# A change to a kernel

A Trainium2 kernel in raw Bass. Each change is traced through the code before it is run; then its result is given, and at the end why.

## The inputs

From the reference program:

~~~python
kernel_name = 'mk_vit_tower_postln_d2_tok_img768_r4_66b065'
~~~

The reference program's inputs, by name, type and shape:

~~~text
x: float32 [32, 3, 84, 84]
L0_tok_conv_w: float32 [192, 3, 16, 16]
L0_tok_conv_b: float32 [192]
L0_tok_pos_table: float32 [1024, 192]
L0_attn_Wq: float32 [192, 48]
L0_attn_Wkv: float32 [192, 384]
L0_attn_Wproj: float32 [192, 192]
L0_attn_bproj: float32 [192]
L0_ffn_Wg: float32 [192, 8]
L0_ffn_W1: float32 [8, 192, 768]
L0_ffn_b1: float32 [8, 768]
L0_ffn_W2: float32 [8, 768, 192]
L0_ffn_b2: float32 [8, 192]
L1_attn_Wq: float32 [192, 384]
L1_attn_Wk: float32 [192, 384]
L1_attn_Wv: float32 [192, 192]
L1_attn_lambda_p: float32 [12, 1, 1]
L1_attn_Wo: float32 [192, 192]
L1_attn_bo: float32 [192]
L1_ffn_Wg: float32 [8, 192]
L1_ffn_bg: float32 [8]
L1_ffn_Wqkv: float32 [576, 192]
L1_ffn_bqkv: float32 [576]
L1_ffn_Wproj: float32 [192, 192]
L1_ffn_bproj: float32 [192]
L1_ffn_A: float32 [8, 16, 192]
L1_ffn_ba: float32 [8, 16]
L1_ffn_Bm: float32 [8, 576, 16]
L1_ffn_bb: float32 [8, 576]
~~~

## The kernel

This version passes the check below. Parts that the changes do not touch are left out, as marked.

~~~python
from contextlib import ExitStack
import concourse.bass as bass
from concourse import mybir
F32 = mybir.dt.float32
F32R = mybir.dt.float32r
I32 = mybir.dt.int32
ALU = mybir.AluOpType
ACT = mybir.ActivationFunctionType
AX = mybir.AxisListType
B, CIN, IMG, PATCH = 32, 3, 84, 16
SIDE = 32
NB = IMG // PATCH
N = NB * NB
T = B * N
C = 192
CA, CB = 128, C - 128
KP = CIN * PATCH * PATCH
KCH = KP // 128
TT = (T + 127) // 128
TP = TT * 128
PAIRS = (TT + 1) // 2
IG = 4
G = B // IG
GT = IG * N
HALF = T // 2
EPS = 1e-5
E, HID = 8, 768
HC = HID // 128
TOPK = 2
PICKS = TOPK * TT
NBLK = (TOPK * T - E) // 128 + E
NDYN = NBLK - E
THR = (T - 1) // 128
WBUF, XBUF, YBUF = 4, 4, 3
TAILR = 80
WCOLS = HID + HC * C
H0, D0 = 8, 24
HG0 = H0 // 2
CH = HG0 * D0
KV = 2 * 128 + C
H1, D1 = 12, 16
HQ = 4
R = 16
ADAPT = 2.0
CONSTS = [("ident", 128), ("mask1", HQ), ("expert_rows", 128), ("iota8", E)]
MOEC = [("tri", 128), ("every", 128), ("iota128", 128), ("thr", THR), ("before", (E + 1) * E * THR), ("over", E),
# ... lines 47 to 52 left out
def rows(t):
    return min(128, T - 128 * t)
def view(ap, dims):
    return bass.AP(tensor=ap.tensor, offset=ap.offset, ap=[list(ap.ap[0])] + [list(d) for d in dims])
def build(nc, io):
    with ExitStack() as ctx:
        def sb(name, shape, dt=F32, scope=ctx):
            return scope.enter_context(nc.sbuf_tensor(name, shape, dt))
        def sem(name):
            return ctx.enter_context(nc.semaphore(name))
        ps = ctx.enter_context(nc.psum_tensor("ps", [128, 8, 512], F32))
# ... lines 64 to 66 left out
        def col(pack, cols, name, r0=0, r1=None):
            at = 0
            for n, width in cols:
                if n == name:
                    return pack[r0:r1 if r1 else pack.shape[0], at:at + width]
                at += width
            raise KeyError(name)
        ident = col(consts, CONSTS, "ident")
        head_mask1 = col(consts, CONSTS, "mask1")
        expert_rows = col(consts, CONSTS, "expert_rows", 0, 104)
        iota8 = col(consts, CONSTS, "iota8")
        moec = sb("moec", [128, sum(w for _, w in MOEC)])
        tri, every, iota128 = (col(moec, MOEC, n) for n in ("tri", "every", "iota128"))
        thresholds, before, over_base = (col(moec, MOEC, n) for n in ("thr", "before", "over"))
        iota_blk, ids, spare_row = (col(moec, MOEC, n) for n in ("iota_blk", "ids", "spare_row"))
        wkv0a, wkv0b = col(w0a, W0A, "wkv0"), col(w0b, W0B, "wkv0")
# ... lines 83 to 89 left out
        wo1a, wo1b = col(w1a, W1A, "wo1"), col(w1b, W1B, "wo1", 0, CB + 1)
        lam_raw = col(w1a, W1A, "lam")
        wg2b = col(w1b, W1B, "wg2", 0, CB + 1)
        wa2a, wa2b = col(w1a, W1A, "wa2"), col(w1b, W1B, "wa2", 0, CB + 1)
        wqkva, wqkvb = col(w1a, W1A, "wqkv"), col(w1b, W1B, "wqkv")
        wbm = col(w1a, W1A, "wbm")
        at_v = sum(w for _, w in W1A[:6]) + 2 * C
        wvg2a = w1a[:, at_v:at_v + C + E]
        wp2a, wp2b = col(w1a, W1A, "wp2"), col(w1b, W1B, "wp2", 0, CB + 1)
        lam_exp = sb("lam_exp", [128, H1])
        lam = sb("lam", [128, 2, 3, HQ])
        neg_half = sb("neg_half", [128, TT])
        x_tok = sb("x_tok", [128, TT, C])
        h_tok = sb("h_tok", [128, TT, C])
        stats = sb("stats", [128, TT, 6])
        mv = sb("mv", [128, TT, 2])
        veps = sb("veps", [128, TT])
        rstd = sb("rstd", [128, TT])
        xa = sb("xa", [CA, TP])
        xb = sb("xb", [CB + 1, TP])
        xpa = sb("xpa", [CA, 32 * B])
        xpb = sb("xpb", [104, 32 * B])
        gate_w = sb("gate_w", [128, 8, G, E])
        gate_s = sb("gate_s", [128, 6, G])
        gates = sb("gates", [128, G, E])
# ... lines 115 to 123 left out
        a0T = sb("a0T", [128, 16, 128], scope=early)
        early.close()
        late = ExitStack()
        v_bd = sb("v_bd", [128, B, 3, 64], scope=late)
        p1 = sb("p1", [128, 2, 3, HQ, 32], scope=late)
        ob = sb("ob", [CB + 1, T], scope=late)
        hwT = sb("hwT", [128, 32 * B], scope=late)
        with ExitStack() as moe:
            sb("below_wqk", [128, 2624], scope=moe)
            wqk_hi = sb("wqk_hi", [128, 4 * C], F32R, scope=moe)
            wqk_lo = sb("wqk_lo", [128, 4 * C], F32R, scope=moe)
            wqk_tail = sb("wqk_tail", [128, 4 * C], F32R, scope=moe)
        s1 = sb("s1", [128, 2, 24, N], scope=late)
        e1 = sb("e1", [128, 2, 24, N], scope=late)
        st1 = sb("st1", [128, 2, 4, 24], scope=late)
        p1T = sb("p1T", [128, 2, 3, 128], scope=late)
        oa = sb("oa", [CA, T], scope=late)
        sb("beside_wqk", [128, 4 * C], scope=late)
        qT = sb("qT", [128, 3, T + 8], scope=late)
        late.close()
        sb("region_one", [128, 16120])
        ffn = ExitStack()
        w1t = sb("w1t", [128, WBUF, WCOLS], scope=ffn)
        w1u = sb("w1u", [TAILR, WBUF, HID], scope=ffn)
        with ExitStack() as first:
            pat = sb("pat", [128, KCH, T + C], scope=first)
            pos_sel = sb("pos_sel", [N + 1, C + T], scope=first)
            posb, sel = pos_sel[:, 0:C], pos_sel[:, C:]
        over_cmp = sb("over_cmp", [128, E * THR], scope=ffn)
# ... lines 153 to 157 left out
        pick_at = sb("pick_at", [128, 2, PICKS], scope=ffn)
        slots = sb("slots", [128, 3, PICKS], I32, scope=ffn)
        in_row = sb("in_row", [128, PICKS, 128], F32R, scope=ffn)
        in_blk = sb("in_blk", [128, PICKS, NBLK], scope=ffn)
# ... lines 162 to 217 left out
        picks_ready, ranks_ready = sem("picks_ready"), sem("ranks_ready")
        onehot_ready, ids_ready = sem("onehot_ready"), sem("ids_ready")
        from_ready, to_ready, expert_ready = sem("from_ready"), sem("to_ready"), sem("expert_ready")
        blk_gate_ready, slot_gate_ready, slot_gate_done = sem("blk_gate_ready"), sem("slot_gate_ready"), sem("slot_gate_done")
        xs_turned, xg_done = sem("xs_turned"), sem("xg_done")
        z_ready, hid_done = sem("z_ready"), sem("hid_done")
        y_ready, ys_done, b2_done = sem("y_ready"), sem("ys_done"), sem("b2_done")
        y2_half = sem("y2_half")
        wqk_cast, wqk_split = sem("wqk_cast"), sem("wqk_split")
        lam_ready = sem("lam_ready")
        v_ready, v_act, v_dve = sem("v_ready"), sem("v_act"), sem("v_dve")
        qk_ready, qk_act, qk_dve = sem("qk_ready"), sem("qk_act"), sem("qk_dve")
        s1_ready, s1_shifted, s1_exp = sem("s1_ready"), sem("s1_shifted"), sem("s1_exp")
        p1_ready, p1T_ready, p1T_done = sem("p1_ready"), sem("p1T_ready"), sem("p1T_done")
        o1_ready, o1_done = sem("o1_ready"), sem("o1_done")
        ce_ready, ha_ready, ha_done, hw_done = sem("ce_ready"), sem("ha_ready"), sem("ha_done"), sem("hw_done")
        def wait(eng, s, value):
            if not isinstance(value, int) or value > 0:
                eng.wait_ge(s, value)
        def tok_bank(first, t):
            return ps[0:rows(t), first + t // 2, (t % 2) * C:(t % 2) * C + C]
        def spread(dst, src, j):
            whole = 512 // N
            cut = 512 - whole * N
            if j == 0:
                return [(view(dst[:, 0:1], [[32, whole], [1, N]]), view(src[:, 0:1], [[N, whole], [1, N]])),
                        (dst[:, 32 * whole:32 * whole + cut], src[:, whole * N:512])]
            rest = N - cut
            return [(dst[:, 32 * whole + cut:32 * whole + N], src[:, 0:rest]),
                    (view(dst[:, 32 * (whole + 1):32 * (whole + 1) + 1], [[32, B - whole - 1], [1, N]]),
                     view(src[:, rest:rest + 1], [[N, B - whole - 1], [1, N]]))]
        def dense(x):
            return x.rearrange("p (b n) -> p b n", n=N)
        def unpadded(x):
            return view(x[:, 0:1], [[32, B], [1, N]])
        QK_ORDER = [("q", 0), ("k", 0), ("q", 1), ("k", 1), ("k", 2), ("q", 2)]
        def adapted(n):
            return view(hwT[:, 512 * n:512 * n + 1], [[32, B // 2], [1, N]])
        def z_bank(j):
            return 2 * (j % 2)
        XT_BANK, Y_BANK = [4, 5], [6, 7]
        B2_AFTER = {1 + p: p for p in range(PAIRS)}
        def y_uses(j):
            return j + sum(b < j for b in B2_AFTER)
        Y_ENDS = {y_uses(j): (ys_done, j + 1) for j in range(NBLK)} | {y_uses(j) + 1: (b2_done, p + 1) for j, p in B2_AFTER.items()}
        def queries_out(quad):
            par, a = quad // 2, quad % 2
            r = slice(32 * quad, 32 * quad + 32)
            return (q0[r, par, a, :, :].rearrange("p (n b) t -> p n b t", n=2),
                    view(ps[r, 4, N * par:N * par + 1], [[512, 2], [2 * N, B // 4], [1, N]]))
        def heads_out(h, r):
            return (s0[32 * h:32 * h + 32, r % 2].rearrange("p (j i) e -> p j i e", i=IG),
                    view(ps[32 * h:32 * h + 32, 0, D0 * h:D0 * h + 1], [[CH, 4], [512, IG], [1, D0]]))
# ... lines 271 to 286 left out
        def _(sp):
            def load(dst, src, s):
                sp.dma_start(dst, src).then_inc(s, 16)
                return 16
            for k in range(KCH):
# ... lines 292 to 297 left out
            def load_block(j, e):
                b = j % WBUF
                if j >= WBUF:
                    sp.wait_ge(y_ready, y_uses(j - WBUF) + 1)
                load(w1t[:, b, :], io["wt"][e], w_in[b])
                load(w1u[:, b, :], io["wu"][e], w_in[b])
# ... lines 304 to 330 left out
        def _(pool):
            count = {}
            def fill(ap, value, s):
                pool.memset(ap, value).then_inc(s, 1)
                count[s] = count.get(s, 0) + 1
                pool.wait_ge(s, count[s])
# ... lines 337 to 346 left out
            def rsqrt(layer):
                for pair in range(PAIRS):
                    ts = slice(2 * pair, min(2 * pair + 2, TT))
                    pool.wait_ge(veps_ready, PAIRS * layer + pair + 1)
                    pool.tensor_tensor(rstd[:, ts], veps[:, ts], neg_half[:, ts], ALU.pow).then_inc(rstd_ready, 1)
                    pool.wait_ge(rstd_ready, PAIRS * layer + pair + 1)
# ... lines 353 to 360 left out
            pool.wait_ge(wqk_cast, 2)
            pool.tensor_tensor(wqk_lo[:, :], wqk1a, wqk_hi[:, :].bitcast(F32), ALU.subtract).then_inc(wqk_split, 1)
            pool.wait_ge(wqk_split, 1)
            pool.tensor_tensor(wqk_tail[CB:128, :], wqk1b, wqk_tail[0:CB, :].bitcast(F32), ALU.subtract).then_inc(wqk_split, 1)
            pool.wait_ge(wqk_split, 2)
            def gather(j):
                b = j % XBUF
                if j >= XBUF:
                    pool.wait_ge(xs_turned, j - XBUF + 1)
                pool.indirect_dma_start(xs[:, b, :], None, io["x_rows"], bass.IndirectOffsetOnAxis(from_row[:, j:j + 1], 0)).then_inc(gathered[b], 16)
            def scatter(j):
                b = j % YBUF
                pool.wait_ge(ys_done, j + 1)
                pool.indirect_dma_start(io["y_rows"], bass.IndirectOffsetOnAxis(to_row[:, j:j + 1], 0), ys[:, b, :], None).then_inc(scattered[b], 16)
# ... lines 375 to 392 left out
        PREP = 10
        PROJ_BANKS = [6, 7, 6, 7]
        def last_group(t):
            return (128 * t + rows(t) - 1) // GT
        @block.tensor
        def _(pe):
            def keep_busy(bank, n, width=128):
                for _ in range(n):
                    pe.matmul(ps[:, bank, 0:width], ident, w1a[:, 0:width] if width > 128 else ident, start=True, stop=True)
            def to_channels(layer, first):
                spare = {0: None, 1: [7] * 4, 2: [3, 3, 3, 0], 3: [4] * 4}[layer]
                for t in range(TT):
                    n = rows(t)
                    at = 128 * (t % 4)
                    if layer and t % 2 == 0:
                        keep_busy(spare[t // 2], 2)
                    if layer:
                        pe.wait_ge(x_ready, (layer - 1) * TT + t + 1)
                    else:
                        pe.wait_ge([x0_dve, x0_act][(t // 2) % 2], t // 4 + 1)
                    pe.transpose(ps[:, first + t // 4, at:at + n], x_tok[0:n, t, 0:CA], ident[0:n, 0:n])
                    pe.transpose(ps[:, first + 2 + t // 4, at:at + n], x_tok[0:n, t, CB:C], ident[0:n, 0:n]).then_inc(xT_ready, 1)
            def padded(x, g):
                return x[:, 128 * g:128 * g + 128]
            def half_of(x, n):
                return view(x[:, 32 * (B // 2) * n:32 * (B // 2) * n + 1], [[32, B // 2], [1, N]])
# ... lines 419 to 424 left out
            for t in range(TT):
                pe.matmul(tok_bank(0, t), sel[:, 128 * t:128 * t + rows(t)], posb,
                          start=False, stop=True, skip_group_check=True).then_inc(conv_done, 1)
            to_channels(0, 4)
            pe.wait_ge(w0_in, 32)
# ... lines 430 to 442 left out
            def turn_a0(r):
                pe.wait_ge(a0_ready, r + 1)
                wait(pe, a0T_done, r - 1)
                for j in range(4):
                    mm = pe.transpose(ps[:, 4 + r % 2, 128 * j:128 * j + 128],
                                      a0[:, r % 2, j // 2, 2 * (j % 2):2 * (j % 2) + 2, :, :], ident)
                mm.then_inc(a0T_ready, 1)
            def keys_by_values(r):
                wait(pe, s0_act, r)
                wait(pe, s0_dve, r)
                for gg in range(2):
                    g = 2 * r + gg
                    for a in range(2):
                        at = CH * (2 * gg + a)
                        for i in range(IG):
                            image = slice(32 * i, 32 * i + N)
                            mm = pe.matmul(ps[:, i, at:at + CH], kv0[image, g, 128 * a:128 * a + 128],
                                           kv0[image, g, 256 + CH * a:256 + CH * a + CH], start=True, stop=True)
                mm.then_inc(s0_ready, 1)
# ... lines 462 to 483 left out
            def project_bias(ts):
                for t in ts:
                    pe.matmul(tok_bank(2, t), xb[CB:CB + 1, 0:rows(t)], bp0, start=(t % 2 == 0), stop=False, skip_group_check=True)
# ... lines 487 to 504 left out
            for t in range(TT):
                if t in (0, 4):
                    pe.wait_ge(xa_done, 3 if t == 0 else 4)
                    pe.wait_ge(xb_done, 3 if t == 0 else 4)
                cols = slice(128 * t, 128 * t + 128)
                pe.matmul(ps[:, 4, E * t:E * t + E], xa[:, cols], wg0a, start=True, stop=False)
                mm = pe.matmul(ps[:, 4, E * t:E * t + E], xb[:, cols], wg0b, start=False, stop=True)
            mm.then_inc(logits_ready, 1)
            def split_product(banks, w_hi, w_lo, w_tail):
                halves = [(ps[:, banks + n, 0:HALF], slice(n * HALF, (n + 1) * HALF)) for n in range(2)]
                for out, tok in halves:
                    pe.matmul(out, w_hi, x_hi[:, tok], start=True, stop=False)
                    pe.matmul(out, w_hi, x_lo[:, tok], start=False, stop=False)
                    pe.matmul(out, w_lo, x_hi[:, tok], start=False, stop=False)
                    pe.matmul(out, w_tail, xt_hi[:, tok], start=False, stop=False)
                for out, tok in halves:
                    mm = pe.matmul(out, w_tail[0:CB + 1], xt_lo[:, tok], start=False, stop=True)
                return mm
            pe.wait_ge(moec_in, 16)
            pe.wait_ge(picks_ready, 1)
            M = lambda t, n: gate_w[0:n, 6, t, :]
# ... lines 526 to 549 left out
            def turn_rows(j):
                pe.wait_ge(gathered[j % XBUF], 16 * (j // XBUF + 1))
                wait(pe, xg_done, 2 * (j - 1))
                bank = XT_BANK[j % 2]
                pe.transpose(ps[:, bank, 0:128], xs[:, j % XBUF, 0:CA], ident)
                pe.transpose(ps[:, bank, 128:256], xs[:, j % XBUF, CB:C], ident).then_inc(xs_turned, 1)
            def block_in(j):
                b = j % WBUF
                pe.wait_ge(xg_done, 2 * (j + 1))
                pe.wait_ge(w_in[b], 32 * (j // WBUF + 1))
                if j == 0:
                    pe.wait_ge(gT_done, 1)
                wait(pe, hid_done, j - 1)
                for k in range(HC):
                    out = ps[:, z_bank(j) + k // 4, 128 * (k % 4):128 * (k % 4) + 128]
                    pe.matmul(out, w1t[:, b, 128 * k:128 * k + 128], xga[:, j % 2, :], start=True, stop=False)
                    mm = pe.matmul(out, w1u[0:CB + 1, b, 128 * k:128 * k + 128], xgb[:, j % 2, :], start=False, stop=True)
                mm.then_inc(z_ready, 1)
            def block_out(j):
                b, use = j % WBUF, y_uses(j)
                pe.wait_ge(hid_done, j + 1)
                if j == 0:
                    pe.wait_ge(to_ready, 1)
                    pe.wait_ge(slot_gate_done, 1)
                if use >= 2:
                    pe.wait_ge(*Y_ENDS[use - 2])
                for k in range(HC):
                    mm = pe.matmul(ps[:, Y_BANK[use % 2], 0:C], hid[:, j % 2, 128 * k:128 * k + 128], w1t[:, b, HID + C * k:HID + C * k + C],
                                   start=(k == 0), stop=(k == HC - 1))
                mm.then_inc(y_ready, 1)
            def bias_out(p, use):
                pe.wait_ge(*Y_ENDS[use - 2])
                for t in range(2 * p, min(2 * p + 2, TT)):
                    mm = pe.matmul(ps[0:rows(t), Y_BANK[use % 2], C * (t % 2):C * (t % 2) + C], gatesT[:, 128 * t:128 * t + rows(t)], b2r,
                                   start=(t % 2 == 0), stop=True, skip_group_check=True)
                mm.then_inc(y_ready, 1)
# ... lines 586 to 596 left out
            def values(gs, terms, start, stop):
                for g in gs:
                    for n, (x, w) in enumerate(terms):
                        mm = pe.matmul(ps[:, 4 + g // 2, 256 * (g % 2):256 * (g % 2) + C], padded(x, g), w,
                                       start=(start and n == 0 and g % 2 == 0), stop=(stop and n == len(terms) - 1), skip_group_check=True)
                return mm
            def query_or_key(n_job, m, terms, start, stop):
                for n in range(2):
                    for j, (w, x) in enumerate(terms):
                        mm = pe.matmul(ps[0:m, 2 * (n_job % 2) + n, 0:HALF], w, half_of(x, n),
                                       start=(start and j == 0), stop=(stop and j == len(terms) - 1))
                return mm
            def attention(call, slots, wa, wb):
                pe.wait_ge(qk_act, QK_JOBS[call])
                pe.wait_ge(qk_dve, QK_JOBS[call])
                pe.wait_ge(v_act, call + 1)
                pe.wait_ge(v_dve, call + 1)
                def scores(g):
                    for bank, slot, row, stack in slots:
                        for i in range(IG):
                            tok = GT * g + N * i
                            keys = k_bd[row:row + 64, stack, :, tok:tok + N]
                            mm = pe.matmul(ps[32 * i:32 * i + 32, 2 * (g % 2) + bank, 4 * N * slot:4 * N * slot + 4 * N],
                                           qT[row:row + 64, stack, tok:tok + 32], keys, start=True, stop=True)
                    mm.then_inc(s1_ready, 1)
                def turn(g):
                    n = G * call + g
                    pe.wait_ge(p1_ready, n + 1)
                    if g >= 1:
                        pe.wait_ge(p1T_done, n)
                    for b in range(3):
                        mm = pe.transpose(ps[:, 4, 128 * b:128 * b + 128], p1[:, g % 2, b, :, :], ident[:, :])
                    mm.then_inc(p1T_ready, 1)
                def times_v(g):
                    n = G * call + g
                    pe.wait_ge(p1T_done, n + 1)
                    if g >= 1:
                        pe.wait_ge(o1_done, n)
                    for b in range(3):
                        for i in range(IG):
                            rr = 64 * (b % 2)
                            col = (128 if b == 2 else 0) + N * i
                            mm = pe.matmul(ps[rr:rr + 64, 5, col:col + N], v_bd[:, IG * g + i, b, :],
                                           p1T[:, g % 2, b, 32 * i:32 * i + N], start=True, stop=True)
                    mm.then_inc(o1_ready, 1)
                def project(t):
                    pe.wait_ge(o1_done, G * call + last_group(t) + 1)
                    if t >= 4 and t % 2 == 0:
                        pe.wait_ge(summed, PAIRS * (2 + call) + t // 2 - 1)
                    cols = slice(128 * t, 128 * t + rows(t))
                    out = ps[0:rows(t), PROJ_BANKS[t // 2], (t % 2) * C:(t % 2) * C + C]
                    pe.matmul(out, oa[:, cols], wa, start=True, stop=False)
                    pe.matmul(out, ob[:, cols], wb, start=False, stop=True).then_inc(proj_ready, 1)
                for step in range(G + 3):
                    if 2 <= step < G + 2:
                        pe.wait_ge(s1_shifted, G * call + step - 1)
                    if 0 < step < G + 2:
                        keep_busy(2 * (step % 2), 2, 384)
                    if step < G:
                        scores(step)
                    if 2 <= step <= G + 1:
                        turn(step - 2)
                    if step >= 3:
                        times_v(step - 3)
                    for t in range(TT):
                        if last_group(t) + 4 == step:
                            project(t)
                for t in range(TT):
                    if last_group(t) + 4 > G + 2:
                        project(t)
            QK_JOBS = [6, 9]
            to_channels(2, 4)
            pe.wait_ge(xa_done, 6)
            pe.wait_ge(xb_done, 6)
            pe.wait_ge(summed, 8)
            pe.wait_ge(wlate_in, 32)
            pe.wait_ge(vbd_zero, 8)
            values(range(G), [(xpa, wv1a), (xpb[0:CB + 1], wv1b)], True, True).then_inc(v_ready, 1)
            pe.wait_ge(wqk_split, 2)
            pe.wait_ge(x_split, 2)
            pe.wait_ge(x_twice, 1)
            for n_job, (kind, stack) in enumerate(QK_ORDER):
                at = (2 * C if kind == "k" else 0) + 128 * stack
                cols = slice(at, at + 128)
                if n_job >= 2:
# ... lines 682 to 689 left out
            def at_group(g, c0, c1):
                return ps[:, 4 + g // 2, 256 * (g % 2) + c0:256 * (g % 2) + c1]
            for g in range(G):
                pe.matmul(at_group(g, 0, C + E), padded(xpa, g), wvg2a, start=(g % 2 == 0), stop=False, skip_group_check=True)
                mm = pe.matmul(at_group(g, C, C + E), padded(xpb[0:CB + 1], g), wg2b, start=False, stop=True, skip_group_check=True)
            mm.then_inc(logits_ready, 1)
            for n in range(2):
# ... lines 697 to 699 left out
            def first_term(n_job):
                c0, m = jobs[n_job]
                query_or_key(n_job, m, [(wqkva[:, c0:c0 + m], xpa)], True, False)
            def second_term(n_job):
                c0, m = jobs[n_job]
                query_or_key(n_job, m, [(wqkvb[:, c0:c0 + m], xpb)], False, False)
            def last_term(n_job):
                c0, m = jobs[n_job]
                query_or_key(n_job, m, [(wbm[:, c0:c0 + m], hwT)], False, True).then_inc(qk_ready, 1)
# ... lines 709 to 733 left out
        def _(act):
            def copy(out, in_):
                return act.activation(out, in_, ACT.Copy)
            def channels_out(layer, first):
                for j in range(2):
                    act.wait_ge(xT_ready, layer * TT + (4 if j == 0 else TT))
                    n = 512 if j == 0 else T - 512
                    outs = spread(xpa, ps[:, first + j, :], j) if layer != 1 else []
                    if layer == 1:
                        outs.append((xa[:, 512 * j:512 * j + n], ps[:, first + j, 0:n]))
                    for out, in_ in outs:
                        ins = copy(out, in_)
                    ins.then_inc(xa_done, 1)
            act.wait_ge(conv_done, 4)
            copy(x_tok[:, 2:4, :], ps[:, 1, 0:2 * C]).then_inc(x0_act, 1)
# ... lines 749 to 756 left out
            for quad in (0, 2):
                ins = copy(*queries_out(quad))
            ins.then_inc(q0_act, 1)
            def a0T_out(r):
                act.wait_ge(a0T_ready, r + 1)
                copy(a0T[:, 4 * r:4 * r + 4, :], ps[:, 4 + r % 2, :]).then_inc(a0T_done, 1)
            for r in range(4):
                act.wait_ge(s0_ready, r + 1)
                for h in (2, 3):
                    ins = copy(*heads_out(h, r))
                ins.then_inc(s0_act, 1)
                if r >= 2:
                    a0T_out(r - 2)
                act.wait_ge(s0_shifted, r + 1)
                act.activation(e0[:, r % 2], s0[:, r % 2], ACT.Exp, scale=D0 ** -0.5).then_inc(s0_exp, 1)
            for half in range(2):
                act.wait_ge(o0_ready, half + 1)
                for out, in_ in reorder(2, half) + reorder(3, half):
                    ins = copy(out, in_)
                ins.then_inc(o0_act, 1)
                if half == 0:
                    a0T_out(2)
                    a0T_out(3)
            channels_out(1, 0)
            def gate_exp(n, tiles):
                act.wait_ge(shift_ready, n + 1)
                act.activation(gate_w[:, 2, 0:tiles], gate_w[:, 1, 0:tiles], ACT.Exp).then_inc(gexp_ready, 1)
            gate_exp(0, TT)
            act.wait_ge(wlate_in, 32)
            copy(wqk_hi[:, :], wqk1a).then_inc(wqk_cast, 1)
            copy(wqk_tail[0:CB, :], wqk1b).then_inc(wqk_cast, 1)
            act.wait_ge(gT_ready, 1)
            copy(gatesT[:, 0:512], ps[0:E, 0, 0:512])
            copy(gatesT[:, 512:T], ps[0:E, 1, 0:T - 512]).then_inc(gT_done, 1)
            for j in range(NBLK):
                act.wait_ge(z_ready, j + 1)
                if j >= 2:
                    act.wait_ge(y_ready, y_uses(j - 2) + 1)
                z = view(ps[:, z_bank(j), 0:1], [[1, HID]])
                act.activation(hid[:, j % 2, :], z, ACT.Relu).then_inc(hid_done, 1)
            act.wait_ge(wlate_in, 32)
            act.activation(lam_exp[:, :], lam_raw[:, :], ACT.Exp).then_inc(lam_ready, 1)
            channels_out(2, 4)
            act.wait_ge(xa_done, 6)
            copy(dense(x_hi[:, :]), unpadded(xpa)).then_inc(x_cast, 1)
            def attention(call, kinds, exps):
                def values_out():
                    act.wait_ge(v_ready, call + 1)
                    for i in (2, 3):
                        for h in range(HQ):
                            src = view(ps[32 * i:32 * i + 32, 4, 16 * h:16 * h + 1], [[256, G], [64, 3], [1, 16]])
                            dst = view(v_bd[32 * h:32 * h + 32, i, 0, 16 * h:16 * h + 1], [[IG * C, G], [64, 3], [1, 16]])
                            mm = copy(dst, src)
                    mm.then_inc(v_act, 1)
                for n_job, (kind, stack, m) in enumerate(kinds):
                    if n_job == call:
                        values_out()
                    act.wait_ge(qk_ready, (6 if call else 0) + n_job + 1)
                    src = ps[0:m, 2 * (n_job % 2) + 1, 0:HALF]
                    if kind == "kq":
                        copy(qT[0:m, stack, HALF:T], ps[m:2 * m, 2 * (n_job % 2) + 1, 0:HALF])
                    if kind == "q":
                        copy(qT[0:m, stack, HALF:T], src).then_inc(qk_act, 1)
                    else:
                        for h in range(HQ):
                            mm = act.activation(k_bd[0:m, stack, h, HALF:T], src, ACT.Copy, scale=head_mask1[0:m, h:h + 1])
                        mm.then_inc(qk_act, 1)
                def p1T_out(g):
                    act.wait_ge(p1T_ready, G * call + g + 1)
                    if g >= 2 or call:
                        act.wait_ge(o1_ready, G * call + g - 1)
                    copy(p1T[:, g % 2, :, :], ps[:, 4, 0:384]).then_inc(p1T_done, 1)
                def o_out(g):
                    act.wait_ge(o1_ready, G * call + g + 1)
                    copy(oa[:, GT * g:GT * g + GT], ps[:, 5, 0:GT])
                    copy(ob[0:CB, GT * g:GT * g + GT], ps[0:CB, 5, 128:128 + GT]).then_inc(o1_done, 1)
                for step in range(G + 3):
                    if step < G:
                        act.wait_ge(s1_shifted, G * call + step + 1)
                        act.activation(e1[:, step % 2, 0:exps], s1[:, step % 2, 0:exps], ACT.Exp, scale=D1 ** -0.5).then_inc(s1_exp, 1)
                    if 2 <= step <= G + 1:
                        p1T_out(step - 2)
                    if step >= 3:
                        o_out(step - 3)
            attention(0, [(x, s, 128) for x, s in QK_ORDER], 24)
            channels_out(3, 0)
            gate_exp(1, G)
            for n in range(2):
                act.wait_ge(ha_ready, n + 1)
                copy(adapted(n), ps[:, 2 + n, 0:HALF].rearrange("p (b n) -> p b n", n=N)).then_inc(ha_done, 1)
            act.wait_ge(gT_ready, 2)
            copy(xpb[96:104, 0:512], ps[0:E, 2, :]).then_inc(gT_done, 1)
            attention(1, [("q", 0, 128), ("k", 0, 128), ("kq", 1, 64)], 12)
        @block.vector
        def _(dve):
            links = [0]
            def link(ins):
                links[0] += 1
                ins.then_inc(dve_chain, 1)
                dve.wait_ge(dve_chain, links[0])
            def over(ap, n):
                return bass.AP(tensor=ap.tensor, offset=ap.offset, ap=[list(d) for d in ap.ap] + [[0, n]])
            dve.wait_ge(conv_done, 2)
            dve.tensor_copy(x_tok[:, 0:2, :], ps[:, 0, 0:2 * C]).then_inc(x0_dve, 1)
            dve.wait_ge(conv_done, 6)
            dve.tensor_copy(x_tok[:, 4:6, :], ps[:, 2, 0:2 * C]).then_inc(x0_dve, 1)
            def channels_out(layer, first):
                for j in range(2):
                    dve.wait_ge(xT_ready, layer * TT + (4 if j == 0 else TT))
                    n = 512 if j == 0 else T - 512
                    outs = spread(xpb[0:CB], ps[CB:128, first + 2 + j, :], j)
                    for out, in_ in outs:
                        ins = dve.tensor_copy(out, in_)
                    ins.then_inc(xb_done, 1)
            dve.wait_ge(pool_set, PREP)
            channels_out(0, 4)
# ... lines 873 to 876 left out
            for quad in (1, 3):
                ins = dve.tensor_copy(*queries_out(quad))
            ins.then_inc(q0_dve, 1)
            def shift0(r):
                dve.wait_ge(s0_ready, r + 1)
                for h in (0, 1):
                    ins = dve.tensor_copy(*heads_out(h, r))
                ins.then_inc(s0_dve, 1)
                dve.wait_ge(s0_dve, r + 1)
                dve.wait_ge(s0_act, r + 1)
                link(dve.tensor_reduce(st0[:, 0, :], s0[:, r % 2], AX.X, ALU.max))
                dve.tensor_tensor(s0[:, r % 2], s0[:, r % 2], over(st0[:, 0, :], D0), ALU.subtract).then_inc(s0_shifted, 1)
            def norm0(r):
                dve.wait_ge(s0_exp, r + 1)
                link(dve.tensor_reduce(st0[:, 1, :], e0[:, r % 2], AX.X, ALU.add))
                link(dve.reciprocal(st0[:, 2, :], st0[:, 1, :]))
                wait(dve, a0T_ready, r - 1)
                for gg in range(2):
                    part = e0[:, r % 2].rearrange("p (g a i) e -> p g i a e", i=IG, g=2)[:, gg]
                    inv = st0[:, 2, :].rearrange("p (g a i) -> p g i a", i=IG, g=2)[:, gg]
                    ins = dve.tensor_tensor(a0[:, r % 2, gg, :, :, 0:D0], part, over(inv, D0), ALU.mult)
                ins.then_inc(a0_ready, 1)
            for r in range(5):
                if r < 4:
# ... lines 901 to 903 left out
            def split_w1(e):
                dve.wait_ge(w1_cast, 2 * (e + 1))
                j = e % 2
                dve.tensor_tensor(w1_lo[:, j, :], w1_raw[:, 0, :], w1_hi[:, j, :].bitcast(F32), ALU.subtract).then_inc(w1_split, 1)
                low = w1_tail[CB:128, j, :]
                dve.tensor_tensor(low, w1_raw[CB:128, 1, :], low.bitcast(F32), ALU.subtract).then_inc(w1_split, 1)
            def split_w2(e):
                dve.wait_ge(w2_cast, 2 * (e + 1))
                j = e % 2
                dve.tensor_tensor(w2_lo[:, j], w2_raw[:, :, 0:CA], w2_hi[:, j].bitcast(F32), ALU.subtract).then_inc(w2_split, 1)
                dve.tensor_tensor(w2_tail[:, j, :, CB:2 * CB], w2_raw[:, :, CA:C], w2_tail[:, j, :, 0:CB].bitcast(F32), ALU.subtract).then_inc(w2_split, 1)
            for half in range(2):
                dve.wait_ge(o0_ready, half + 1)
                for out, in_ in reorder(0, half) + reorder(1, half):
                    ins = dve.tensor_copy(out, in_)
                ins.then_inc(o0_dve, 1)
            def stats_of(layer, pair, first, res):
                t0, t1 = 2 * pair, min(2 * pair + 2, TT)
                n = rows(t0)
# ... lines 923 to 939 left out
            def normalized(layer, pair):
                dve.wait_ge(rstd_ready, PAIRS * layer + pair + 1)
                for t in range(2 * pair, min(2 * pair + 2, TT)):
                    n = rows(t)
                    dve.tensor_scalar(x_tok[0:n, t, :], h_tok[0:n, t, :], mv[0:n, t, 0:1], rstd[0:n, t:t + 1],
                                      ALU.subtract, ALU.mult).then_inc(x_ready, 1)
            def layernorm(layer, banks, res):
                for pair in range(PAIRS):
                    stats_of(layer, pair, banks[pair], res)
                    if pair >= 1:
                        normalized(layer, pair - 1)
                normalized(layer, PAIRS - 1)
            layernorm(0, [2, 3, 4, 5], x_tok)
            halves = [slice(0, 512), slice(512, T)]
            for j, cols in enumerate(halves):
                dve.wait_ge(xT_ready, TT + (4 if j == 0 else TT))
                dve.tensor_copy(xb[0:CB, cols], ps[CB:128, 2 + j, 0:cols.stop - cols.start]).then_inc(xb_done, 1)
            def gating(n, factor, src):
                tiles = src.ap[-2][1] if len(src.ap) == 3 else src.ap[1][1] * src.ap[2][1]
                W = lambda k: gate_w[:, k, 0:tiles, :]
                S = lambda k: gate_s[:, k, 0:tiles]
                grid = view(iota8[:, 0:1], [[0, tiles], [1, E]])
                dve.wait_ge(logits_ready, n + 1)
                dve.tensor_copy(W(0), src).then_inc(logits_read, 1)
                dve.wait_ge(logits_read, n + 1)
                link(dve.tensor_reduce(S(0), W(0), AX.X, ALU.max))
                dve.tensor_tensor(W(1), W(0), over(S(0), E), ALU.subtract).then_inc(shift_ready, 1)
                for pick in range(2):
                    src, top, hot = W(0) if pick == 0 else W(5), S(pick), W(3 + pick)
# ... lines 969 to 1003 left out
            dve.tensor_tensor(blk_ids[:, :, :, :], over(in_blk[:, :, :], 2), view(ids, [[2, PICKS], [0, NBLK], [1, 2]]), ALU.mult)
            dve.tensor_tensor(in_row[:, :, :], over(slots[:, 1, :], 128), view(iota128, [[0, PICKS], [1, 128]]), ALU.is_equal).then_inc(onehot_ready, 1)
            link(dve.tensor_tensor(picked[:, :, :, :], hot, view(gates[:, 0, 0:1], [[0, TOPK], [1, TT * E]]).rearrange("p k (t e) -> p k t e", e=E), ALU.mult))
            link(dve.tensor_reduce(pick_at[:, 1, :].rearrange("p (k t) -> p k t", k=TOPK), picked[:, :, :, :], AX.X, ALU.add))
            dve.tensor_tensor(blk_gate[:, :, :], in_blk[:, :, :], over(pick_at[:, 1, :], NBLK), ALU.mult).then_inc(blk_gate_ready, 1)
            dve.wait_ge(ids_ready, 1)
            found = ps[:, 6, 0:2 * NBLK].rearrange("p (b v) -> p b v", v=2)
# ... lines 1011 to 1020 left out
            def turned(j):
                dve.wait_ge(xs_turned, j + 1)
                wait(dve, z_ready, j - 1)
                bank = XT_BANK[j % 2]
                dve.tensor_copy(xga[:, j % 2, :], ps[:, bank, 0:128]).then_inc(xg_done, 1)
                dve.tensor_copy(xgb[0:CB, j % 2, :], ps[CB:128, bank, 128:256]).then_inc(xg_done, 1)
            turned(0)
            turned(1)
# ... lines 1029 to 1046 left out
            link(dve.tensor_copy(dense(xt_hi[0:CB, :]), unpadded(xpb[0:CB, :])))
            dve.tensor_tensor(dense(xt_lo[0:CB, :]), unpadded(xpb[0:CB, :]), dense(xt_hi[0:CB, :].bitcast(F32)), ALU.subtract).then_inc(x_split, 1)
            dve.wait_ge(x_cast, 1)
            dve.tensor_tensor(dense(x_lo[:, :]), unpadded(xpa), dense(x_hi[:, :].bitcast(F32)), ALU.subtract).then_inc(x_split, 1)
            dve.wait_ge(lam_ready, 1)
            dve.wait_ge(vbd_zero, 8)
            for bank, slot, h in ((0, 1, 0), (1, 1, 4), (1, 2, 8)):
                link(dve.tensor_scalar(lam[:, bank, slot, :], lam_exp[:, h:h + HQ], -1.0, None, ALU.mult))
            def attention(call, kinds, two_sets):
                def values_out():
                    dve.wait_ge(v_ready, call + 1)
                    for i in (0, 1):
                        for h in range(HQ):
                            src = view(ps[32 * i:32 * i + 32, 4, 16 * h:16 * h + 1], [[256, G], [64, 3], [1, 16]])
                            dst = view(v_bd[32 * h:32 * h + 32, i, 0, 16 * h:16 * h + 1], [[IG * C, G], [64, 3], [1, 16]])
                            ins = dve.tensor_copy(dst, src)
                    ins.then_inc(v_dve, 1)
                for n_job, (kind, stack, m) in enumerate(kinds):
                    if n_job == call:
                        values_out()
                    dve.wait_ge(qk_ready, (6 if call else 0) + n_job + 1)
                    src = ps[0:m, 2 * (n_job % 2), 0:HALF]
                    if kind == "kq":
                        dve.tensor_copy(qT[0:m, stack, 0:HALF], ps[m:2 * m, 2 * (n_job % 2), 0:HALF])
                    if kind == "q":
                        dve.tensor_copy(qT[0:m, stack, 0:HALF], src).then_inc(qk_dve, 1)
                    else:
                        dve.tensor_tensor(k_bd[0:m, stack, :, 0:HALF], view(src, [[0, HQ], [1, HALF]]),
                                          over(head_mask1[0:m, :], HALF), ALU.mult).then_inc(qk_dve, 1)
                def shift(g):
                    n = G * call + g
                    dve.wait_ge(s1_ready, n + 1)
                    first = 2 * (g % 2)
                    if two_sets:
                        parts = [(0, 24, view(ps[:, first, 0:1], [[512, 2], [N, 12], [1, N]]))]
                    else:
                        parts = [(0, 8, view(ps[:, first, 0:1], [[N, 8], [1, N]])), (8, 12, view(ps[:, first + 1, 0:1], [[N, 4], [1, N]]))]
                    for a, b, src in parts:
                        top = st1[:, g % 2, 0, a:b]
                        s = s1[:, g % 2, a:b, :]
                        if two_sets:
                            top2 = top.rearrange("p (a b) -> p a b", a=2)
                            s = s.rearrange("p (a b) m -> p a b m", a=2)
                        else:
                            top2 = top
                        link(dve.tensor_reduce(top2, src, AX.X, ALU.max))
                        ins = dve.tensor_tensor(s, src, over(top2, N), ALU.subtract)
                    ins.then_inc(s1_shifted, 1)
                def norm(g):
                    n = G * call + g
                    k = 24 if two_sets else 12
                    dve.wait_ge(s1_exp, n + 1)
                    e = e1[:, g % 2, 0:k, :]
                    total, inv, coef = (st1[:, g % 2, j, 0:k] for j in (1, 2, 3))
                    link(dve.tensor_reduce(total, e, AX.X, ALU.add))
                    link(dve.reciprocal(inv, total))
                    if g >= 2 or call:
                        dve.wait_ge(p1T_ready, n - 1)
                    p = p1[:, g % 2]
                    if two_sets:
                        link(dve.tensor_tensor(coef, inv, lam[:, :, :, :].rearrange("p a b c -> p (a b c)"), ALU.mult))
                        link(dve.tensor_tensor(e, e, over(coef, N), ALU.mult))
                        blk = e.rearrange("p (a b c) m -> p a b c m", a=2, b=3)
                        dve.tensor_tensor(p[:, 0:2, :, 0:N], blk[:, :, 0], blk[:, :, 1], ALU.add)
                        dve.tensor_tensor(p[:, 2, :, 0:N], blk[:, 0, 2], blk[:, 1, 2], ALU.add).then_inc(p1_ready, 1)
                    else:
                        dve.tensor_tensor(view(p[:, 0, 0, 0:1], [[256, 2], [32, HQ], [1, N]]),
                                          e[:, 0:8].rearrange("p (a b) m -> p a b m", a=2),
                                          over(inv[:, 0:8].rearrange("p (a b) -> p a b", a=2), N), ALU.mult)
                        dve.tensor_tensor(p[:, 1, :, 0:N], e[:, 8:12], over(inv[:, 8:12], N), ALU.mult).then_inc(p1_ready, 1)
                for step in range(G + 1):
                    if step < G:
                        shift(step)
                    if step >= 1:
                        norm(step - 1)
            attention(0, [(x, s, 128) for x, s in QK_ORDER], True)
            layernorm(2, PROJ_BANKS, x_tok)
            channels_out(3, 0)
            gating(1, ADAPT, view(ps[:, 4, C:C + 1], [[256, G], [1, E]]))
            dve.wait_ge(gT_ready, 2)
            dve.tensor_copy(xpb[96:104, 512:1024], ps[0:E, 3, :]).then_inc(gT_dve, 1)
            for n in range(2):
                dve.wait_ge(ha_done, n + 1)
                dve.wait_ge(ce_ready, n + 1)
                dve.tensor_tensor(adapted(n), adapted(n), ps[:, 2 + n, 0:HALF].rearrange("p (b n) -> p b n", n=N), ALU.mult).then_inc(hw_done, 1)
            attention(1, [("q", 0, 128), ("k", 0, 128), ("kq", 1, 64)], False)
            layernorm(3, PROJ_BANKS, x_tok)
def kernel(**inputs):
# ... lines 1135 to 1139 left out
    x = a["x"][:, :, :crop, :crop].reshape(B, CIN, NB, PATCH, NB, PATCH)
    tok = np.arange(T)
    row = np.arange(128)
    at = np.arange(NB) * SIDE // NB
    pos = a["L0_tok_pos_table"].reshape(SIDE, SIDE, C)[at][:, at].reshape(N, C)
    def stacked(w):
        w = w.reshape(C, 2, C)
        return np.concatenate([w[:, 0, :128], w[:, 1, :128], w[:, 0, 128:], w[:, 1, 128:]], axis=1)
    def cut(w):
        return np.concatenate([w[..., :CA], w[..., C:C + CA], w[..., C + CA:2 * C], w[..., CA:C], w[..., 2 * C:]], axis=-1)
    def pack(rows, cols, parts):
        out = np.zeros((rows, sum(w for _, w in cols)), np.float32)
        c = 0
        for name, width in cols:
            for r, v in parts[name]:
                out[r:r + v.shape[0], c:c + width] = v
            c += width
        return out
# ... lines 1158 to 1171 left out
    top = {k: [(0, v[:CA])] for k, v in full.items()}
# ... lines 1173 to 1179 left out
    consts = {
# ... lines 1181 to 1183 left out
        "iota8": [(0, np.tile(np.arange(E) - E, (128, 1)))],
# ... lines 1185 to 1211 left out
    for name, v in arrays.items():
        feed[f"in_{name}"] = np.ascontiguousarray(v)
        io[name] = nc.dram_tensor(f"in_{name}", v.shape, F32, kind="ExternalInput").ap()
    io["x_rows"] = nc.dram_tensor("x_rows", (T, C), F32).ap()
    io["y_rows"] = nc.dram_tensor("y_rows", (TOPK * T + 128 * NBLK, C), F32).ap()
    io["out"] = nc.dram_tensor("out", (T, C), F32, kind="ExternalOutput").ap()
# ... lines 1218 to 1221 left out
~~~

## The check

Each version is built for the chip and then run in the instruction-level simulator with its race detector on. The run must end, and the outputs must be finite and agree with the reference within bounds. A version can fail by a data race, a semaphore race, a deadlock, NaN or inf, wrong values, a read of memory that it has not written, or a refusal by the build. The simulator fills memory that was never written with NaN and refuses most reads of bytes that still belong to an earlier tile.

## Change 1, to the kernel above

~~~diff
--- before.py
+++ after.py
@@ -99,6 +99,7 @@
         lam_exp = sb("lam_exp", [128, H1])
         lam = sb("lam", [128, 2, 3, HQ])
         neg_half = sb("neg_half", [128, TT])
+        neg_ident = sb("neg_ident", [128, 128])
         x_tok = sb("x_tok", [128, TT, C])
         h_tok = sb("h_tok", [128, TT, C])
         stats = sb("stats", [128, TT, 6])
@@ -133,7 +134,7 @@
             wqk_hi = sb("wqk_hi", [128, 4 * C], F32R, scope=moe)
             wqk_lo = sb("wqk_lo", [128, 4 * C], F32R, scope=moe)
             wqk_tail = sb("wqk_tail", [128, 4 * C], F32R, scope=moe)
-        s1 = sb("s1", [128, 2, 24, N], scope=late)
+        sb("beside_e1", [128, 2, 24, N], scope=late)
         e1 = sb("e1", [128, 2, 24, N], scope=late)
         st1 = sb("st1", [128, 2, 4, 24], scope=late)
         p1T = sb("p1T", [128, 2, 3, 128], scope=late)
@@ -227,7 +228,8 @@
         lam_ready = sem("lam_ready")
         v_ready, v_act, v_dve = sem("v_ready"), sem("v_act"), sem("v_dve")
         qk_ready, qk_act, qk_dve = sem("qk_ready"), sem("qk_act"), sem("qk_dve")
-        s1_ready, s1_shifted, s1_exp = sem("s1_ready"), sem("s1_shifted"), sem("s1_exp")
+        s1_ready, s1_top, s1_sub, s1_exp = sem("s1_ready"), sem("s1_top"), sem("s1_sub"), sem("s1_exp")
+        neg_done = sem("neg_done")
         p1_ready, p1T_ready, p1T_done = sem("p1_ready"), sem("p1T_ready"), sem("p1T_done")
         o1_ready, o1_done = sem("o1_ready"), sem("o1_done")
         ce_ready, ha_ready, ha_done, hw_done = sem("ce_ready"), sem("ha_ready"), sem("ha_done"), sem("hw_done")
@@ -612,13 +614,23 @@
                 pe.wait_ge(v_act, call + 1)
                 pe.wait_ge(v_dve, call + 1)
                 def scores(g):
+                    if g >= 2 or call:
+                        pe.wait_ge(s1_exp, G * call + g - 1)
                     for bank, slot, row, stack in slots:
                         for i in range(IG):
                             tok = GT * g + N * i
                             keys = k_bd[row:row + 64, stack, :, tok:tok + N]
                             mm = pe.matmul(ps[32 * i:32 * i + 32, 2 * (g % 2) + bank, 4 * N * slot:4 * N * slot + 4 * N],
-                                           qT[row:row + 64, stack, tok:tok + 32], keys, start=True, stop=True)
+                                           qT[row:row + 64, stack, tok:tok + 32], keys, start=(slot == 0), stop=False, skip_group_check=True)
                     mm.then_inc(s1_ready, 1)
+                def subtract(g):
+                    pe.wait_ge(s1_top, G * call + g + 1)
+                    for bank in range(2):
+                        heads = HQ * sum(b == bank for b, *_ in slots)
+                        first = HQ * sum(b < bank for b, *_ in slots)
+                        mm = pe.matmul(ps[:, 2 * (g % 2) + bank, 0:heads * N], neg_ident[:, :], view(st1[:, g % 2, 0, first:first + 1], [[1, heads], [0, N]]),
+                                       start=False, stop=True, skip_group_check=True)
+                    mm.then_inc(s1_sub, 1)
                 def turn(g):
                     n = G * call + g
                     pe.wait_ge(p1_ready, n + 1)
@@ -648,10 +660,8 @@
                     pe.matmul(out, oa[:, cols], wa, start=True, stop=False)
                     pe.matmul(out, ob[:, cols], wb, start=False, stop=True).then_inc(proj_ready, 1)
                 for step in range(G + 3):
-                    if 2 <= step < G + 2:
-                        pe.wait_ge(s1_shifted, G * call + step - 1)
-                    if 0 < step < G + 2:
-                        keep_busy(2 * (step % 2), 2, 384)
+                    if 1 <= step <= G:
+                        subtract(step - 1)
                     if step < G:
                         scores(step)
                     if 2 <= step <= G + 1:
@@ -665,6 +675,7 @@
                     if last_group(t) + 4 > G + 2:
                         project(t)
             QK_JOBS = [6, 9]
+            pe.wait_ge(neg_done, 1)
             to_channels(2, 4)
             pe.wait_ge(xa_done, 6)
             pe.wait_ge(xb_done, 6)
@@ -796,6 +807,7 @@
                 act.activation(hid[:, j % 2, :], z, ACT.Relu).then_inc(hid_done, 1)
             act.wait_ge(wlate_in, 32)
             act.activation(lam_exp[:, :], lam_raw[:, :], ACT.Exp).then_inc(lam_ready, 1)
+            act.activation(neg_ident[:, :], ident, ACT.Copy, scale=-1.0).then_inc(neg_done, 1)
             channels_out(2, 4)
             act.wait_ge(xa_done, 6)
             copy(dense(x_hi[:, :]), unpadded(xpa)).then_inc(x_cast, 1)
@@ -831,13 +843,19 @@
                     copy(oa[:, GT * g:GT * g + GT], ps[:, 5, 0:GT])
                     copy(ob[0:CB, GT * g:GT * g + GT], ps[0:CB, 5, 128:128 + GT]).then_inc(o1_done, 1)
                 for step in range(G + 3):
-                    if step < G:
-                        act.wait_ge(s1_shifted, G * call + step + 1)
-                        act.activation(e1[:, step % 2, 0:exps], s1[:, step % 2, 0:exps], ACT.Exp, scale=D1 ** -0.5).then_inc(s1_exp, 1)
                     if 2 <= step <= G + 1:
                         p1T_out(step - 2)
                     if step >= 3:
                         o_out(step - 3)
+                    if step < G:
+                        act.wait_ge(s1_sub, G * call + step + 1)
+                        first = 2 * (step % 2)
+                        if exps == 24:
+                            act.activation(e1[:, step % 2].rearrange("p (a b) m -> p a b m", a=2), view(ps[:, first, 0:1], [[512, 2], [N, 12], [1, N]]),
+                                           ACT.Exp, scale=D1 ** -0.5).then_inc(s1_exp, 1)
+                        else:
+                            act.activation(e1[:, step % 2, 0:8], view(ps[:, first, 0:1], [[N, 8], [1, N]]), ACT.Exp, scale=D1 ** -0.5)
+                            act.activation(e1[:, step % 2, 8:12], view(ps[:, first + 1, 0:1], [[N, 4], [1, N]]), ACT.Exp, scale=D1 ** -0.5).then_inc(s1_exp, 1)
             attention(0, [(x, s, 128) for x, s in QK_ORDER], 24)
             channels_out(3, 0)
             gate_exp(1, G)
@@ -1073,7 +1091,7 @@
                     else:
                         dve.tensor_tensor(k_bd[0:m, stack, :, 0:HALF], view(src, [[0, HQ], [1, HALF]]),
                                           over(head_mask1[0:m, :], HALF), ALU.mult).then_inc(qk_dve, 1)
-                def shift(g):
+                def top_of(g):
                     n = G * call + g
                     dve.wait_ge(s1_ready, n + 1)
                     first = 2 * (g % 2)
@@ -1083,15 +1101,10 @@
                         parts = [(0, 8, view(ps[:, first, 0:1], [[N, 8], [1, N]])), (8, 12, view(ps[:, first + 1, 0:1], [[N, 4], [1, N]]))]
                     for a, b, src in parts:
                         top = st1[:, g % 2, 0, a:b]
-                        s = s1[:, g % 2, a:b, :]
                         if two_sets:
-                            top2 = top.rearrange("p (a b) -> p a b", a=2)
-                            s = s.rearrange("p (a b) m -> p a b m", a=2)
-                        else:
-                            top2 = top
-                        link(dve.tensor_reduce(top2, src, AX.X, ALU.max))
-                        ins = dve.tensor_tensor(s, src, over(top2, N), ALU.subtract)
-                    ins.then_inc(s1_shifted, 1)
+                            top = top.rearrange("p (a b) -> p a b", a=2)
+                        ins = dve.tensor_reduce(top, src, AX.X, ALU.max)
+                    ins.then_inc(s1_top, 1)
                 def norm(g):
                     n = G * call + g
                     k = 24 if two_sets else 12
@@ -1116,7 +1129,7 @@
                         dve.tensor_tensor(p[:, 1, :, 0:N], e[:, 8:12], over(inv[:, 8:12], N), ALU.mult).then_inc(p1_ready, 1)
                 for step in range(G + 1):
                     if step < G:
-                        shift(step)
+                        top_of(step)
                     if step >= 1:
                         norm(step - 1)
             attention(0, [(x, s, 128) for x, s in QK_ORDER], True)
~~~

### Trace

1. Hunks in order.
 - Allocates `neg_ident` [128,128] F32.
 - Renames `s1` to an unused placeholder `beside_e1` of the same shape.
 - Replaces `s1_shifted` with `s1_top` and `s1_sub`, and adds `neg_done`.
 - PE `scores`: adds an `s1_exp` wait and the flags `start=(slot == 0)`, `stop=False`. A new `subtract(g)` adds -max into banks 2(g%2) and 2(g%2)+1.
 - PE loop: removes the `s1_shifted` waits and `keep_busy`; puts `subtract(step - 1)` before `scores(step)`.
 - PE: waits on `neg_done`. ACT: writes `neg_ident` from `ident`.
 - ACT loop: `exp` reads PSUM and moves after `p1T_out` and `o_out`.
 - DVE: `shift` becomes `top_of`, which only computes the max into `st1[:, g%2, 0]`.

2. Layout. `beside_e1` holds 2·24·25 = 1200 floats, as `s1` did, so every later offset within `late` is unchanged. The late sizes sum to 8736 + 7352 = 16088 floats, inside `region_one` of 16120. `neg_ident` adds 512 bytes per partition; the whole total cannot be formed from the printed lines, and the growth is small. Net semaphores: +2.

3. `neg_ident`. ACT writes it after `lam_exp` with `ACT.Copy, scale=-1.0`, an immediate scale. PE passes `pe.wait_ge(neg_done, 1)` before `to_channels(2, 4)`, far ahead of the first `subtract`. ACT gets there after its relu loop, whose last waits are met by PE block work earlier in PE's stream, so the wait can be met. `ident` has long been used by PE transposes whose results ACT waited for, which orders the constants load before this read.

4. Is the accumulation right? N = 25, so each slot spans 100 columns and three slots span 300, within a bank. For slot 0, image i writes partitions 32i..32i+31 with start. The Trainium skill's PSUM page says this clears the bits of the whole bank on that quadrant alone. Slot 1 then finds clear bits and overwrites columns 100..199; slot 2 does 200..299. `subtract` has `start=False` over all 128 partitions and finds every bit set in its columns, so it adds. This needs slot 0 issued before slots 1 and 2 of its bank; the slots lists sit in omitted lines, so their order is unseen. The lam positions and the stack packing fit an order by slot, and no printed line contradicts it.

5. `subtract` operands. The stationary operand is -I, 128×128; the moving one is `st1` [128, heads, 25] with a zero last step, both F32 in SBUF; the output is at most 300 columns. `query_or_key` likewise pairs a 2-D output with a 3-D moving view. Call 0: bank 0 has 12 heads from 0, bank 1 has 12 from 12, matching the reduce into `(a b)` with a=2. Call 1: the DVE parts are 8 heads in bank 0 and 4 in bank 1; with slots to match, the firsts are 0 and 8. Output row p gets -top[p], which is the subtraction wanted.

6. Can a bad row spread, since the product contracts all 128 partitions? Rows 25..31 of each image are the next tokens' queries, finite. For g=7, i=3, tok = 775 and the slice ends at 807, inside `qT`'s T+8 = 808. Columns 800..806 are pad, and their fill is in omitted pool lines. The old exp also ran over those rows, so NaN there would already arise on the way in the version that passes the check; a finite pad times zero is harmless.

7. PSUM reuse. For g=0, `top_of(0)` waits `s1_ready` 1; `subtract(0)` waits `s1_top` 1; exp(0) waits `s1_sub` 1. `scores(2)` takes the same banks 0 and 1 and waits `s1_exp` ≥ 1, which is exp(0). A middle trip, `scores(5)`: ≥ 4, so exp(3) is done. Call 1, g=0: ≥ 7, covering call 0's exp(6) on banks 0 and 1; g=1: ≥ 8. While DVE reads banks for g, PE is on `subtract(g-1)` in the other pair, or banks 4 to 7, until `s1_top`. No two engines share a bank unordered here.

8. Does removal of the `s1_shifted` waits expose later PE writes? After call 0, `to_channels(3, ...)` waits `x_ready`, which DVE produces after norm(7), itself behind `s1_exp` 8. Its `keep_busy` on bank 4 precedes that wait, but `times_v(7)` already waited for ACT's p1T copy of that bank. The removed `keep_busy` wrote the score banks and produced nothing used.

9. SBUF reuse. `st1` top of g is rewritten by `top_of(g+2)`, behind `scores(g+2)`, which PE issues after `subtract(g)`. The tensor-engine page says matmuls start and complete in program order, so `s1_ready` covers that read. `e1[g%2]`: norm(g-2) precedes `top_of(g)` on DVE, whose `s1_top` leads through `s1_sub` to exp(g); the old ordering returns by two hops. `norm` reads `st1` rows 1..3, not row 0. In call 1 the second reduce and the second exp carry the increment; DVE and ACT queues are strict FIFO by the PSUM page.

10. Does the ACT reorder deadlock? At step s, ACT waits for turn(s-2) and times_v(s-3) before exp(s). At step s PE does `subtract(s-1)`, needing top_of(s-1); `scores(s)`, needing exp(s-2); turn(s-2), needing norm(s-2), hence exp(s-2); times_v(s-3), needing p1T_out(s-3) and o_out(s-4), both from ACT step s-1. None needs exp(s). Exp(s) needs `subtract(s)` at PE step s+1, hence top_of(s), which follows norm(s-2) on DVE.
 First trips: exp(0) has no earlier waits, and PE step 1 runs `subtract(0)` before `scores(1)`. Last: step 8 runs `subtract(7)`, which exp(7) needs at ACT step 7, while PE step 7 needs only exp(5). The `summed` wait arises in `project(4)` at step 10: last_group(4) = 639//100 = 6. DVE has by then what it needs to finish its loop.

11. Semaphores. `s1_top` is raised only by DVE, `s1_sub` only by PE and `neg_done` only by ACT, once per group or once in all. Call 1 continues from 8. No value can be met by a foreign increment.

12. Mid-group read. DVE reads scores before any `stop=True`. The PSUM page allows a synchronised read of a partial sum, and `skip_group_check=True` is set on both matmuls.

13. Weighing: no fault follows from the printed lines. The riskiest new access is `subtract` accumulating onto the scores, closed by `start=(slot == 0)` together with `pe.wait_ge(s1_top, ...)`, subject to the unseen slot order. Reuse of those banks is closed by `pe.wait_ge(s1_exp, G * call + g - 1)`. The forecast is that the version passes.

Verdict before the run: it passes the check (chance of passing: 83 in 100).

### Result

The version passed the check. It also gave the right result on a Trainium2 chip.

## Why change 1 passed

A near version produced NaN or inf:

~~~text
NonfiniteError: st1 has 10900 nonfinite elements, 42.578125%
~~~

From that version to this one:

~~~diff
--- before.py
+++ after.py
@@ -622,5 +622,5 @@
                             keys = k_bd[row:row + 64, stack, :, tok:tok + N]
                             mm = pe.matmul(ps[32 * i:32 * i + 32, 2 * (g % 2) + bank, 4 * N * slot:4 * N * slot + 4 * N],
-                                           qT[row:row + 64, stack, tok:tok + 32], keys, start=True, stop=True)
+                                           qT[row:row + 64, stack, tok:tok + 32], keys, start=(slot == 0), stop=False, skip_group_check=True)
                     mm.then_inc(s1_ready, 1)
                 def subtract(g):
~~~

The easiest place to break was the accumulation in `subtract(g)`. It adds -max with `start=False`, so every score column must still have its written bit set.

The deciding rule is from the Trainium skill's PSUM page: a starting matmul clears the bits of its whole bank on the quadrants it writes, not only its own columns. `start=(slot == 0)` clears once per bank and quadrant. Later slots find clear bits, overwrite and set them, so `subtract` adds everywhere.

The near version has `start=True` in every slot. Each start clears the bits of the slots before it, and `subtract` then overwrites those scores with -max. Where max is large, the exponentials can underflow, the total becomes 0 and its reciprocal infinite.

The message fits: 10900 at 42.578125% means 25600 elements, which is 128·8·25, so call 1. The likely read is `over(inv[:, 0:8]...)` in `norm`; `subtract`'s moving view of `st1` has the same size. In entries it is 10900/25 = 436, which fits within the 512 that one cleared slot of four heads gives. The near version's behaviour on a chip: not run.

The trace in hindsight. The forecast was right. Step 4 decided it: `start=(slot == 0)` clears once, and `subtract` then adds.

Step 7 is false in "While DVE reads banks for g, PE is on `subtract(g-1)`": PE issues `subtract(g-1)` before `scores(g)`, and matmuls complete in order, so it is finished when `s1_ready` lets DVE read. The conclusion stands.

Step 4 rested on the unseen slot order, step 6 on an unseen pad fill and step 10 partly on left-out `stats_of`. The passing run settles these for the check. The recounts agree: 16088 floats, tok 775, `s1_exp` 7 and 8, last_group(4) = 6.

To carry over. When a later matmul is to accumulate onto several column slots of one PSUM bank, check that only the first matmul in each bank and quadrant starts, because a later start clears the earlier slots' bits.
